# A change to a kernel

A Trainium2 kernel in raw Bass. Each change is traced through the code before it is run; then its result is given, and at the end why.

## The inputs

The reference program's inputs, by name, type and shape:

~~~text
x: float32 [32, 100, 256]
ctx_1024: float32 [32, 361, 256]
L0_attn_Wq_down: float32 [256, 1024]
L0_attn_Wk_down: float32 [256, 1024]
L0_attn_Wv_down: float32 [256, 1024]
L0_attn_Wq_up_c: float32 [64, 8]
L0_attn_Wq_up_e: float32 [64, 8]
L0_attn_Wk_up_c: float32 [64, 8]
L0_attn_Wk_up_e: float32 [64, 8]
L0_attn_Wv_up: float32 [64, 16]
L0_attn_Wc: float32 [256, 256]
L0_xattn_Wq: float32 [256, 256]
L0_xattn_bq: float32 [256]
L0_xattn_Wk: float32 [256, 256]
L0_xattn_bk: float32 [256]
L0_xattn_Wv: float32 [256, 256]
L0_xattn_bv: float32 [256]
L0_xattn_Wo: float32 [256, 256]
L0_xattn_bo: float32 [256]
L0_ffn_gate_w: float32 [64, 256]
L0_ffn_gate_b: float32 [64]
L0_ffn_w1: float32 [64, 176, 256]
L0_ffn_w2: float32 [64, 256, 176]
L0_ffn_w3: float32 [64, 176, 256]
L0_ffn_ws1: float32 [352, 256]
L0_ffn_ws2: float32 [256, 352]
L0_ffn_ws3: float32 [352, 256]
L1_attn_Wq: float32 [256, 256]
L1_attn_bq: float32 [256]
L1_attn_Wk: float32 [256, 256]
L1_attn_bk: float32 [256]
L1_attn_Wv: float32 [256, 256]
L1_attn_bv: float32 [256]
L1_attn_Wo: float32 [256, 256]
L1_attn_bo: float32 [256]
L1_xattn_Wqkv: float32 [768, 256]
L1_xattn_Wout: float32 [256, 256]
L1_xattn_b_out: float32 [256]
L1_xattn_Wgate: float32 [256, 256]
L1_xattn_b_gate: float32 [256]
L1_xattn_gamma: float32 [256]
L1_xattn_beta: float32 [256]
L1_ffn_norm1_w: float32 [256]
L1_ffn_w1: float32 [1024, 256]
L1_ffn_act_scale: float32 [1]
L1_ffn_act_bias: float32 [1]
L1_ffn_norm2_w: float32 [1024]
L1_ffn_w2: float32 [256, 1024]
~~~

## The kernel

This version passes the check below. Parts that the changes do not touch are left out, as marked.

~~~python
from contextlib import ExitStack
import numpy as np
import concourse.bass as bass
from concourse import mybir
F32 = mybir.dt.float32
F32R = mybir.dt.float32r
BF16 = mybir.dt.bfloat16
U32 = mybir.dt.uint32
ALU = mybir.AluOpType
ACT = mybir.ActivationFunctionType
AXIS_X = mybir.AxisListType.X
T = 100
D = 256
P = 128
KC = D // P
# ... lines 16 to 22 left out
LEAD = 4
# ... lines 24 to 26 left out
    def before(i, u, j=0, steps=1):
# ... lines 28 to 37 left out
        self.eng, self.sem, self.i, self.per_iter, self.k = eng, sem, i, per_iter, 0
# ... lines 39 to 41 left out
    def wait(self, back=0):
# ... lines 43 to 45 left out
class Store:
# ... lines 47 to 51 left out
    def sb(self, name, shape, dt=F32):
        return self.ctx.enter_context(self.nc.sbuf_tensor(f"{self.stage}_{name}", shape, dt))
    def ps(self, name, shape, dt=F32):
        return self.ctx.enter_context(self.nc.psum_tensor(f"{self.stage}_{name}", shape, dt))
    def sem(self, name):
        self.semaphores.append(self.nc.alloc_semaphore(f"{self.stage}_{name}"))
        return self.semaphores[-1]
# ... lines 59 to 82 left out
        self.wk = self.keep("wk", [P, KC, D], w["L0_xattn_Wk"].rearrange(kp, p=P))
        self.wq = self.keep("wq", [P, KC, D], w["L0_xattn_Wq"].rearrange(kp, p=P))
        self.wv = self.keep("wv", [P, KC, D], w["L0_xattn_Wv"].rearrange(kp, p=P))
        self.wo = self.keep("wo", [P, KC, D], w["L0_xattn_Wo"].rearrange(kp, p=P))
        self.bq, self.bk, self.bv = (self.keep(n, [P, KC], w["L0_xattn_" + n]) for n in ("bq", "bk", "bv"))
        self.bo = self.keep("bo", [T, D], w["L0_xattn_bo"].to_broadcast([T, D]))
        self.ident = self.keep("ident", [P, P], w["ident"])
        self.v_bd = [self.keep(f"v_bd{k}", [P, 4, 96], w["v_ones"]) for k in range(2)]
# ... lines 91 to 94 left out
        self.ident = self.keep("ident", [P, P], w["ident"])
# ... lines 96 to 102 left out
        self.earlier = self.keep("earlier", [P, P], w["earlier"])
# ... lines 104 to 106 left out
        self.ident = self.keep("ident", [P, P], w["ident"])
# ... lines 108 to 114 left out
        self.wv = self.keep("wv", [P, KC, D], w["L1_wvT"].rearrange(kp, p=P))
        self.wo = self.keep("wo", [P, KC, D], w["L1_woT"].rearrange(kp, p=P))
        self.b_col = self.keep("b_col", [P, 2 * KC], w["L1_bqk_col"])
        self.bv = self.keep("bv", [T, D], w["L1_bv"].to_broadcast([T, D]))
        self.bo = self.keep("bo", [T, D], w["L1_bo"].to_broadcast([T, D]))
        self.ident = self.keep("ident", [P, P], w["ident"])
# ... lines 121 to 131 left out
        self.wq, self.wk, self.wv = (self.keep(n, [P, KC, D], wqkv[:, :, k * D:(k + 1) * D]) for k, n in enumerate(("wq", "wk", "wv")))
# ... lines 133 to 140 left out
        self.ident = self.keep("ident", [P, P], w["ident"])
# ... lines 142 to 155 left out
        self.ident = self.keep("ident", [P, P], w["ident"])
class Norm:
    def __init__(self, s, nc, rows=T, tag="", lots=None):
        lots = lots or s.U
        self.U = s.U
        self.nc, self.rows = nc, rows
# ... lines 162 to 168 left out
        self.var_ready = s.sem(tag + "var_ready")
# ... lines 170 to 193 left out
def self_attention(nc, NB, x_in, x_out, w, later_weights):
# ... lines 195 to 197 left out
    with ExitStack() as ctx:
# ... lines 199 to 203 left out
        wv = s.sb("wv", [P, KC, D])
# ... lines 205 to 207 left out
        ident = s.sb("ident", [P, P])
# ... lines 209 to 213 left out
        x_t = s.sb("x_t", [T, 2, D])
        x_res = s.sb("x_res", [T, 2, D])
        xT = s.sb("xT", [P, 2, KC, T])
# ... lines 217 to 226 left out
        yT = s.sb("yT", [P, KC, T])
# ... lines 228 to 245 left out
        x_turned, xT_ready = s.sem("x_turned"), s.sem("xT_ready")
        qk_done, roped, copied, summed = (s.sem(n) for n in ("qk_done", "roped", "copied", "summed"))
        kq_turned, kqT_ready = s.sem("kq_turned"), s.sem("kqT_ready")
        scored, masked_ready, max_ready = s.sem("scored"), s.sem("masked_ready"), s.sem("max_ready")
        q2_turned, q2_ready = s.sem("q2_turned"), s.sem("q2_ready")
        shifted, exp_ready = s.sem("shifted"), s.sem("exp_ready")
        v_done, v_ready = s.sem("v_done"), s.sem("v_ready")
        av_done, oT_ready = s.sem("av_done"), s.sem("oT_ready")
        y_turned, rec_ready, y_ready = s.sem("y_turned"), s.sem("rec_ready"), s.sem("y_ready")
        yT_turned, yT_ready, o_done, r_ready = (s.sem(n) for n in ("yT_turned", "yT_ready", "o_done", "r_ready"))
# ... lines 256 to 259 left out
        with nc.Block() as block:
# ... lines 261 to 301 left out
            def _(pe):
# ... lines 303 to 329 left out
                def turn_rows(b):
                    k = b[1] % 2
                    pe.wait_ge(x_loaded[k], loads_of(b, 1))
                    for c in range(KC):
                        last = nc.tensor.transpose(C[0][:, c * T:(c + 1) * T], x_t[:, k, c * P:(c + 1) * P], ident[:T, :T])
                    last.then_inc(x_turned, 1)
# ... lines 336 to 460 left out
            def _(act):
# ... lines 462 to 469 left out
                def queries_out(b):
                    act.wait_ge(q2_turned, at(b, 1, 1))
                    act.wait_ge(shifted, at(later(b, -1), 1, 1))
                    nc.scalar.activation(q2T[:].rearrange("p g t -> p (g t)"), C[1][:, 0:G * T], ACT.Copy).then_inc(q2_ready, 1)
# ... lines 474 to 484 left out
                def y_out(b):
                    act.wait_ge(yT_turned, at(b, 1, 1))
                    act.wait_ge(o_done, at(later(b, -1), 1, 1))
                    nc.scalar.activation(yT[:].rearrange("p c t -> p (c t)"), C[2][:, 0:KC * T], ACT.Copy).then_inc(yT_ready, 1)
                def exponential(b):
                    act.wait_ge(shifted, at(b, 1, 1))
                    act.wait_ge(av_done, at(later(b, -1), 1, 1))
                    nc.scalar.activation(prob[:].rearrange("p (h a) -> p h a", h=HPG), A[:T, :, 0:G * T], ACT.Exp,
                                         scale=EXP_SCALE).then_inc(exp_ready, 1)
                def values_out(b):
                    k = b[1] % 2
                    act.wait_ge(v_done, at(b, 1, 1))
                    act.wait_ge(av_done, at(later(b, -2), 1, 1))
                    nc.scalar.activation(v1[:, k, :, 0:DH], C[0][:T, 2 * T:2 * T + D].rearrange("p (h d) -> p h d", d=DH),
                                         ACT.Copy).then_inc(v_ready, 1)
                def rows_out(b):
                    k = b[1] % 2
                    act.wait_ge(x_turned, at(b, 1, 1))
                    act.wait_ge(v_done, at(later(b, -2), 1, 1))
                    nc.scalar.activation(xT[:, k].rearrange("p c t -> p (c t)"), C[0][:, 0:KC * T], ACT.Copy).then_inc(xT_ready, 1)
                def kq_out(b, half):
# ... lines 506 to 508 left out
                    nc.scalar.activation(kqT[:, k, 2 * half:2 * half + 2, :].rearrange("p j a -> p (j a)"), C[1 + half][:, 0:4 * T],
                                         ACT.Copy).then_inc(kqT_ready, 1)
                def body(b, has):
                    if has(0):
                        queries_out(b)
# ... lines 514 to 521 left out
                    if has(3):
                        act.wait_ge(x_turned, at(later(b, 3), 1, 1))
                    if has(1):
                        values_out(later(b, 1))
                    if has(3):
                        rows_out(later(b, 3))
# ... lines 528 to 532 left out
            def _(pool):
                for sem, per in ((summed, 1), (o_rstd_ready, 1)):
                    pool.sem_inc(sem, per * LEAD)
# ... lines 536 to 559 left out
            def _(dve):
# ... lines 561 to 564 left out
                for sem, per in ((roped, 1), (masked_ready, 1), (max_ready, 1), (rec_ready, 1), (y_ready, 1), (r_ready, 1), (o_stats_ready, 1), (o_mv_ready, 1),
                                 (o_var_ready, 1), (out_ready, 1)):
                    dve.sem_inc(sem, per * LEAD)
# ... lines 568 to 572 left out
                fused_out(2, wv[:])
                dve.wait_ge(up_in, 32)
                dve.wait_ge(w_in, W_ALL)
                nc.vector.tensor_copy(identb[:], ident[:T, :T])
                nc.vector.tensor_copy(causal[:], causalf[:]).then_inc(const_ready, 1)
                def rope(b):
# ... lines 579 to 581 left out
                    for dst, table in ((rot_c, cos), (rot_s, sin)):
                        last = nc.vector.tensor_tensor(dst[:], src, table[:].unsqueeze(1).to_broadcast([T, 2 * HEADS, E2]), ALU.mult)
                    last.then_inc(roped, 1)
                def mask(b):
                    dve.wait_ge(scored, at(b, 1, 1))
                    dve.wait_ge(max_ready, at(later(b, -1), 1, 1))
                    nc.vector.tensor_tensor(masked[:].rearrange("p h (j t) -> p h j t", t=T), A[:T, :, 0:G * T].rearrange("p h (j t) -> p h j t", t=T),
                                            later_keys[:].unsqueeze(1).unsqueeze(1).to_broadcast([T, HPG, G, T]), ALU.add).then_inc(masked_ready, 1)
                def maxima(b):
# ... lines 591 to 593 left out
                    nc.vector.tensor_reduce(kq[:, k, 1, :, DH:DH + 1].rearrange("p (j h) o -> p j (h o)", j=G),
                                            masked[:].rearrange("p h (j t) -> p j h t", t=T),
                                            axis=AXIS_X, op=ALU.max).then_inc(max_ready, 1)
                def divide(b):
                    dve.wait_ge(y_turned, at(b, 1, 1))
                    heads = C[3][:T, :].rearrange("p (h d) -> p h d", d=32)
                    nc.vector.reciprocal(rec[:].unsqueeze(2), heads[:, :, DH:DH + 1]).then_inc(rec_ready, 1)
                    dve.wait_ge(rec_ready, at(b, 1, 1))
                    dve.wait_ge(yT_turned, at(later(b, -1), 1, 1))
                    nc.vector.tensor_tensor(y[:].rearrange("p (h d) -> p h d", d=DH), heads[:, :, 0:DH],
                                            rec[:].unsqueeze(2).to_broadcast([T, HEADS, DH]), ALU.mult).then_inc(y_ready, 1)
                def add_residual(b):
                    k = b[1] % 2
                    dve.wait_ge(o_done, at(b, 1, 1))
                    dve.wait_ge(res_loaded[k], loads_of(b, 1))
                    dve.wait_ge(out_ready, at(later(b, -1), 1, 1))
                    nc.vector.tensor_tensor(r[:], C[2][:T, 0:D], x_res[:, k, :], ALU.add).then_inc(r_ready, 1)
                    dve.wait_ge(r_ready, at(b, 1, 1))
# ... lines 612 to 637 left out
def cross_attention_strided(nc, NB, x_in, x_out, w, src_len, slot_rows, contrib, held):
    NH = 8
    HD = D // NH
    KPH = -(-src_len // NH)
    KFULL = src_len - (KPH - 1) * NH
    assert KFULL == 1
    SLOT = 64
    PAIRS = NH // 2
    PW = 2 * (HD + 1)
    LANES = 4
    SLOT_ROWS, PART_ROWS = 2, 5
    with held.ctx:
        s = held.s
        wq = held.wq
        wk = held.wk
        wv = held.wv
        wo = held.wo
        bq = held.bq
        bk = held.bk
        bv = held.bv
        bo = held.bo
        ident = held.ident
        x_t = s.sb("x_t", [T, 2, D])
        x_res = s.sb("x_res", [T, 2, D])
        x_bo = s.sb("x_bo", [T, 2, D])
# ... lines 663 to 669 stand in the diff
        pT = s.sb("pT", [P, PAIRS, T])
        rec = s.sb("rec", [T, PAIRS, 2])
        y = s.sb("y", [T, D])
        yT = s.sb("yT", [P, KC, T])
        r = s.sb("r", [T, 2, D])
        x_o = s.sb("x_o", [T, 2, D])
        stats = s.sb("stats", [T, 6])
        mv = s.sb("mv", [T, 2, 2])
        var = s.sb("var", [T, 1])
        rstd = s.sb("rstd", [T, 2, 1])
        power = s.sb("power", [T, 1])
# ... lines 681 to 696 stand in the diff
        y_turned, yT_ready, o_done, xbo_ready, r_ready = (s.sem(n) for n in ("y_turned", "yT_ready", "o_done", "xbo_ready", "r_ready"))
        stats_ready, mv_ready, var_ready, rstd_ready, out_ready = (s.sem(n) for n in ("stats_ready", "mv_ready", "var_ready", "rstd_ready", "out_ready"))
# ... lines 699 to 704 stand in the diff
            return prob[:, k].rearrange("t (g r) s -> t r g s", r=LANES)[:, :, :, lo:hi]
# ... lines 706 to 712 stand in the diff
                for k in range(2):
                    sp.sem_inc(stored[k], 16)
                slots = slot_rows.rearrange("(n p r) d -> n p (r d)", p=P, r=SLOT_ROWS)
                parts = contrib.rearrange("(n p r) d -> n p (r d)", p=P, r=PART_ROWS)
                def rows(b):
                    k = b[1] % 2
                    sp.wait_ge(x_turned, at(b, 1, -1))
                    sp.dma_start(x_t[:, k, :], x_in[number(b)]).then_inc(x_loaded[k], 16)
                def context(b):
                    k = b[1] % 2
                    sp.wait_ge(v_done, at(b, 1, -1))
                    sp.dma_start(ctxT[:, k].rearrange("p k h s -> p k (h s)"), w["ctxT"][number(b)]).then_inc(ctx_loaded[k], 16)
# ... lines 725 to 749 left out
                    if has(-2):
                        store(later(b, -2))
                periods(sp, NB, FIRST, LAST, REACH, body)
                for k in range(2):
                    sp.wait_ge(stored[k], 16 * (NB // 2) + 16)
# ... lines 755 to 785 stand in the diff
                    pe.wait_ge(xT_ready, at(b, 1, 1))
                    pe.wait_ge(q_ready, at(b, 1, 0))
                    pe.wait_ge(v_ready, at(b, 1, 0))
                    for g in range(KC):
                        for c in range(KC):
                            last = nc.tensor.matmul(QV[:, g * T:(g + 1) * T], wq[:, c, g * P:(g + 1) * P], xT[:, k, c, :],
                                                    start=(c == 0), stop=(c == KC - 1))
                    last.then_inc(q_done, 1)
                def values(b):
                    k = b[1] % 2
# ... lines 796 to 818 stand in the diff
                    k = b[1] % 2
                    pe.wait_ge(prob_ready, at(b, 1, 1))
                    pe.wait_ge(pT_ready, at(b, 1, 0))
                    for p in range(PAIRS):
                        last = nc.tensor.transpose(PT[:, p * T:(p + 1) * T], prob[:, k, 2 * p:2 * p + 2, :].rearrange("t h s -> t (h s)"), ident[:T, :T])
                    last.then_inc(p_turned, 1)
                def mix(b):
# ... lines 826 to 864 stand in the diff
                        mix(b)
# ... lines 866 to 872 stand in the diff
                def exponentials(b):
                    k = b[1] % 2
# ... lines 875 to 895 stand in the diff
                    for g in range(KC):
                        last = nc.scalar.activation(qT[:, g, :], QV[:, g * T:(g + 1) * T], ACT.Identity, bias=bq[:, g:g + 1])
                    last.then_inc(q_ready, 1)
                def values_out(b):
                    k = b[1] % 2
                    act.wait_ge(v_done, at(b, 1, 1))
                    act.wait_ge(av_done, at(later(b, -2), 1, 1))
                    v = QV[:, KC * T:KC * T + D].rearrange("p (n f) -> p n f", f=2 * HD)
                    nc.scalar.activation(v_bd[k][0:KPH, :, 0:HD], v[0:KPH, :, 0:HD], ACT.Copy)
# ... lines 905 to 920 stand in the diff
            def _(pool):
                for sem in (xbo_ready, rstd_ready):
                    pool.sem_inc(sem, LEAD)
                nc.gpsimd.memset(zero[:], 0.0).then_inc(zero_set, 1)
                nc.gpsimd.memset(ln_eps[:], LN_EPS)
# ... lines 926 to 929 left out
                def add_bias(b):
                    k = b[1] % 2
                    pool.wait_ge(res_loaded[k], loads_of(b, 1))
                    pool.wait_ge(r_ready, at(later(b, -2), 1, 1))
                    nc.gpsimd.tensor_tensor(x_bo[:, k, :], x_res[:, k, :], bo[:], ALU.add).then_inc(xbo_ready, 1)
                def root(b):
                    k = b[1] % 2
                    pool.wait_ge(var_ready, at(b, 1, 1))
                    pool.wait_ge(out_ready, at(later(b, -2), 1, 1))
                    nc.gpsimd.tensor_tensor(rstd[:, k, :], var[:], power[:], ALU.pow).then_inc(rstd_ready, 1)
                def body(b, has):
                    if has(0):
                        add_bias(b)
                    if has(-1):
                        root(later(b, -1))
# ... lines 945 to 951 stand in the diff
                dve.wait_ge(power_set, 1)
                dve.wait_ge(w_in, W_ALL)
                def maxima(b):
                    dve.wait_ge(scored, at(b, 1, 1))
                    dve.wait_ge(less_ready, at(b, 1, 0))
                    nc.vector.tensor_reduce(smax[:], scores(0, KPH - 1), axis=AXIS_X, op=ALU.max).then_inc(first_max, 1)
                    dve.wait_ge(first_max, at(b, 1, 1))
                    nc.vector.tensor_tensor(smax[:, 0, 0:1], smax[:, 0, 0:1], S[:T, 0, KPH - 1:KPH], ALU.max).then_inc(max_ready, 1)
                def less(b):
                    k = b[1] % 2
                    dve.wait_ge(max_ready, at(b, 1, 1))
                    dve.wait_ge(p_turned, at(later(b, -2), 1, 1))
                    nc.vector.tensor_tensor(of_lanes(k, 0, KPH - 1), scores(0, KPH - 1),
# ... lines 965 to 973 stand in the diff
                    nc.vector.tensor_copy(pT[:].rearrange("p n t -> p (n t)"), PT[:, 0:PAIRS * T]).then_inc(pT_ready, 1)
                def finish(b):
                    k = b[1] % 2
                    dve.wait_ge(rstd_ready, at(b, 1, 1))
                    dve.wait_ge(stored[k], 16 * (b[1] // 2) + 16 + b[0] * 16)
                    nc.vector.tensor_scalar(x_o[:, k, :], r[:, k, :], mv[:, k, 0:1], rstd[:, k, :], ALU.subtract, ALU.mult).then_inc(out_ready, 1)
                def residual(b):
                    k = b[1] % 2
# ... lines 982 to 988 stand in the diff
                    dve.wait_ge(mv_ready, at(b, 1, 0))
                    nc.vector.bn_stats(stats[:], r[:, k, :]).then_inc(stats_ready, 1)
                    dve.wait_ge(stats_ready, at(b, 1, 1))
                    dve.wait_ge(out_ready, at(later(b, -2), 1, 1))
                    nc.vector.memset(spare[:], 0.0)
                    nc.vector.bn_aggr(mv[:, k, :], stats[:]).then_inc(mv_ready, 1)
                    dve.wait_ge(mv_ready, at(b, 1, 1))
                    dve.wait_ge(rstd_ready, at(b, 1, 0))
                    nc.vector.tensor_tensor(var[:], mv[:, k, 1:2], ln_eps[:], ALU.add).then_inc(var_ready, 1)
                def divide(b):
                    dve.wait_ge(av_done, at(b, 1, 1))
                    dve.wait_ge(y_ready, at(b, 1, 0))
                    nc.vector.reciprocal(rec[:], products()[:, :, :, HD]).then_inc(rec_ready, 1)
                    dve.wait_ge(rec_ready, at(b, 1, 1))
                    dve.wait_ge(y_turned, at(b, 1, 0))
                    nc.vector.tensor_tensor(y[:].rearrange("t (n two c) -> t n two c", two=2, c=HD), products()[:, :, :, 0:HD],
                                            rec[:].unsqueeze(3).to_broadcast([T, PAIRS, 2, HD]), ALU.mult).then_inc(y_ready, 1)
                def body(b, has):
                    if has(0):
                        maxima(b)
# ... lines 1009 to 1020 stand in the diff
                periods(dve, NB, FIRST, LAST, REACH, body)
EXPERTS = 64
TOPK = 6
CAP = 128
# ... lines 1025 to 1030 left out
ROW = D + 16
NOWHERE = 1048576.0
def route(nc, NB, x_in, w, slot_rows, xz, held, ffn):
    NT = NB * T // P
    M = FS // HC
    with held.ctx:
# ... lines 1037 to 1042 left out
        ident = held.ident
        earlier = held.earlier
# ... lines 1045 to 1047 left out
        x_t = s.sb("x_t", [P, 2, D])
        x_again = s.sb("x_again", [P, 2, ROW])
        xT = s.sb("xT", [P, 2, KC, P])
# ... lines 1051 to 1073 left out
        TX, GL, RK, Z = (s.ps(n, [P, 512]) for n in ("TX", "GL", "RK", "Z"))
        H1 = [s.ps(f"H1_{k}", [P, 512]) for k in range(2)]
        H3 = [s.ps(f"H3_{k}", [P, 512]) for k in range(2)]
# ... lines 1077 to 1079 left out
        x_turned, xT_ready, gated, up_done, ranked, z_done = (s.sem(n) for n in ("x_turned", "xT_ready", "gated", "up_done", "ranked", "z_done"))
        nmax_ready, e_ready, rec_ready, biased_ready, top_ready, index_ready = (s.sem(n) for n in (
            "nmax_ready", "e_ready", "rec_ready", "biased_ready", "top_ready", "index_ready"))
# ... lines 1083 to 1097 left out
        with nc.Block() as block:
            @block.sync
            def _(sp):
                def rows(b):
                    k = b[1] % 2
                    sp.wait_ge(x_turned, at(b, 1, -1))
                    sp.dma_start(x_t[:, k, :], x_tiles[number(b)]).then_inc(x_loaded[k], 16)
                def again(b):
                    k = b[1] % 2
                    sp.wait_ge(scattered[k], loads_of(later(b, -2), TOPK))
# ... lines 1108 to 1127 left out
            def _(pe):
                for sem in (x_turned, gated, up_done, ranked, z_done):
                    pe.sem_inc(sem, LEAD)
# ... lines 1131 to 1133 left out
                def turn_rows(b):
                    k = b[1] % 2
                    pe.wait_ge(x_loaded[k], loads_of(b, 1))
                    pe.wait_ge(xT_ready, at(b, 1, 0))
                    for c in range(KC):
                        last = nc.tensor.transpose(TX[:, c * P:(c + 1) * P], x_t[:, k, c * P:(c + 1) * P], ident[:])
                    last.then_inc(x_turned, 1)
                def logits(b):
                    k = b[1] % 2
                    pe.wait_ge(xT_ready, at(b, 1, 1))
                    pe.wait_ge(e_ready, at(b, 1, 0))
                    for c in range(KC):
                        last = nc.tensor.matmul(GL[:, 0:EXPERTS], xT[:, k, c, :], gate[:, c, :], start=(c == 0), stop=(c == KC - 1))
                    last.then_inc(gated, 1)
                def up(b):
                    k = b[1] % 2
                    pe.wait_ge(hT_ready, at(later(b, -2), 1, 1))
                    for bank, ws in ((H1[k], ws1), (H3[k], ws3)):
                        for m in range(M):
                            for c in range(KC):
                                last = nc.tensor.matmul(bank[:HC, m * P:(m + 1) * P], ws[:, c, m * HC:(m + 1) * HC], xT[:, k, c, :],
# ... lines 1155 to 1169 left out
                def body(b, has):
# ... lines 1171 to 1178 left out
                    if has(2):
                        turn_rows(later(b, 2))
# ... lines 1181 to 1184 left out
            def _(act):
                for sem in (xT_ready, e_ready, th_ready):
                    act.sem_inc(sem, LEAD)
                def rows_out(b):
                    k = b[1] % 2
                    act.wait_ge(x_turned, at(b, 1, 1))
                    act.wait_ge(up_done, at(later(b, -2), 1, 1))
                    nc.scalar.activation(xT[:, k].rearrange("p c t -> p (c t)"), TX[:, 0:KC * P], ACT.Copy).then_inc(xT_ready, 1)
                def exponentials(b):
                    k = b[1] % 2
                    act.wait_ge(nmax_ready, at(b, 1, 1))
                    act.wait_ge(rec_ready, at(b, 1, 0))
                    act.wait_ge(picked_ready, at(later(b, -2), 1, 1))
                    nc.scalar.activation(e[:, k, :], GL[:, 0:EXPERTS], ACT.Exp, bias=nmax[:], accum_out=esum[:]).then_inc(e_ready, 1)
# ... lines 1199 to 1384 left out
def experts(nc, NB, w, slot_rows, contrib, held):
    with held.ctx:
        s, U = held.s, held.s.U
        done, before = counts(U)
        ident, choice_no, expert = held.ident, held.choice_no, held.expert
        w13 = s.sb("w13", [P, U, KC, 2 * FE])
        w2 = s.sb("w2", [HC, U, 2, D])
        x_t = s.sb("x_t", [P, U, ROW])
# ... lines 1393 to 1397 left out
        xT = s.sb("xT", [P, U, KC, P])
# ... lines 1399 to 1407 left out
        x_turned, up_done, h_turned, y_done = s.sem("x_turned"), s.sem("up_done"), s.sem("h_turned"), s.sem("y_done")
        xT_ready, th_ready, y_ready = s.sem("xT_ready"), s.sem("th_ready"), s.sem("y_ready")
# ... lines 1410 to 1537 left out
def linear_attention(nc, NB, xz, contrib, x_out, held):
# ... lines 1539 to 1543 left out
    with held.ctx:
        s = held.s
        wqk = held.wqk
        wv = held.wv
        wo = held.wo
        b_col = held.b_col
        b_half = s.sb("b_half", [P, 2 * KC])
        bv = held.bv
        bo = held.bo
        ident = held.ident
# ... lines 1554 to 1556 left out
        rows = s.sb("rows", [T, 2, 2, TOPK, D])
# ... lines 1558 to 1560 left out
        x_bo = s.sb("x_bo", [T, 2, 2, D])
        xT = s.sb("xT", [P, KC, W2T])
# ... lines 1563 to 1580 left out
        yT = s.sb("yT", [P, KC, W2T])
# ... lines 1582 to 1601 left out
        stats_ready, mv_ready, var_ready, rstd_ready = (s.sem(n) for n in ("stats_ready", "mv_ready", "var_ready", "rstd_ready"))
        x3_ready, kept, nmean_ready, shift_ready, x_turned, xT_ready = (s.sem(n) for n in ("x3_ready", "kept", "nmean_ready", "shift_ready", "x_turned", "xT_ready"))
        qk_done, th_ready, qk_ready, qke_ready = (s.sem(n) for n in ("qk_done", "th_ready", "qk_ready", "qke_ready"))
        v_done, v_ready, qk_turned, tok_ready = (s.sem(n) for n in ("v_done", "v_ready", "qk_turned", "tok_ready"))
# ... lines 1606 to 1608 left out
        esummed, rec_ready, comp_ready, vc_ready = (s.sem(n) for n in ("esummed", "rec_ready", "comp_ready", "vc_ready"))
        kv_done, kv_ready, attended, g_ready, y_ready = (s.sem(n) for n in ("kv_done", "kv_ready", "attended", "g_ready", "y_ready"))
        y_turned, yT_ready, o_done, r_ready, out_ready = (s.sem(n) for n in ("y_turned", "yT_ready", "o_done", "r_ready", "out_ready"))
# ... lines 1612 to 1626 left out
        with nc.Block() as block:
# ... lines 1628 to 1707 left out
            def _(pe):
# ... lines 1709 to 1713 left out
                def turn_rows(b):
                    k = b[1] % 2
                    pe.wait_ge(x3_ready, at(b, 1, 1))
                    pe.wait_ge(tok_ready, at(later(b, -1), 2, 2))
                    for c in range(KC):
                        for two in range(2):
                            o = c * W2T + two * T
                            last = nc.tensor.transpose(X[0][:, o:o + T], x_3[:, k, two, c * P:(c + 1) * P], ident[:T, :T])
                    last.then_inc(x_turned, 1)
# ... lines 1723 to 1855 left out
            def _(act):
# ... lines 1857 to 1860 left out
                def normalise(b):
# ... lines 1862 to 1865 left out
                    for two in range(2):
                        last = nc.scalar.activation(x_3[:, k, two, :], acc[:, k, two, :], ACT.Identity, scale=rstd[:, two:two + 1],
                                                    bias=shift[:, two:two + 1])
                    last.then_inc(x3_ready, 1)
                def finish(b):
# ... lines 1871 to 1873 left out
                    for two in range(2):
                        last = nc.scalar.activation(x_o[:, k, two, :], r[:, k, two, :], ACT.Identity, scale=rstd[:, 2 + two:3 + two],
                                                    bias=shift[:, 2 + two:3 + two])
                    last.then_inc(out_ready, 1)
                def rows_out(b):
                    act.wait_ge(x_turned, at(b, 1, 1))
                    act.wait_ge(v_done, at(later(b, -1), 1, 1))
                    nc.scalar.activation(xT[:].rearrange("p c t -> p (c t)"), X[0][:, 0:KC * W2T], ACT.Copy).then_inc(xT_ready, 1)
# ... lines 1882 to 2090 left out
def cross_attention(nc, NB, x_in, x_out, w, src_len, held):
# ... lines 2092 to 2100 left out
    with held.ctx:
        s = held.s
        wq = held.wq
        wk = held.wk
        wv = held.wv
# ... lines 2106 to 2117 left out
        ident = held.ident
# ... lines 2119 to 2131 left out
        yT = s.sb("yT", [P, KC, T])
# ... lines 2133 to 2146 left out
        nothing = s.sb("nothing", [ROWS, LOTS])
# ... lines 2148 to 2162 left out
        stats_ready, mv_ready, var_ready, rstd_ready, shift_ready, normed = (s.sem(n) for n in (
# ... lines 2164 to 2167 left out
        scored, max_ready = s.sem("scored"), s.sem("max_ready")
# ... lines 2169 to 2171 left out
        v_done, v_ready = s.sem("v_done"), s.sem("v_ready")
        av_done, oT_ready = s.sem("av_done"), s.sem("oT_ready")
        y_turned, rec_ready, y_ready = s.sem("y_turned"), s.sem("rec_ready"), s.sem("y_ready")
        yT_turned, yT_ready, o_done = s.sem("yT_turned"), s.sem("yT_ready"), s.sem("o_done")
        less_ready, dg_ready, th_ready, dif_ready, r_ready = (s.sem(n) for n in ("less_ready", "dg_ready", "th_ready", "dif_ready", "r_ready"))
# ... lines 2177 to 2182 left out
        with nc.Block() as block:
# ... lines 2184 to 2216 left out
            def _(pe):
# ... lines 2218 to 2229 left out
                def turn_rows(b):
                    k = b[1] % 2
                    pe.wait_ge(normed, at(b, 1, 1))
                    for c in range(KC):
                        if c == 0:
                            pe.wait_ge(kqT_ready, at(later(b, -1), G, G))
                        else:
                            pe.wait_ge(dg_ready, at(later(b, -4), 1, 1))
                        for n in range(LOTS):
                            o = n * STEP if n < NCH else src_len
                            last = nc.tensor.transpose(C[1 + c][:, o:o + ROWS], rows_n[:, k, n, c * P:(c + 1) * P], ident[:ROWS, :ROWS])
                        last.then_inc(turned, 1)
# ... lines 2242 to 2407 left out
            def _(act):
# ... lines 2409 to 2414 left out
                def queries_out(b):
                    act.wait_ge(q2_turned, at(b, 1, 1))
                    act.wait_ge(shifted, at(later(b, -1), NCH, NCH))
                    nc.scalar.activation(q2T[:].rearrange("p g t -> p (g t)"), C[0][:, 0:G * T], ACT.Copy).then_inc(q2_ready, 1)
                def rows_out(b):
                    k = b[1] % 2
                    act.wait_ge(v_done, at(later(b, -2), 2, 2))
                    for c in range(KC):
                        act.wait_ge(turned, at(b, KC, c + 1))
                        nc.scalar.activation(rows_T[:, k, c, :], C[1 + c][:, 0:WIDE], ACT.Identity,
                                             scale=gamma[:, c:c + 1], bias=beta[:, c:c + 1]).then_inc(rowsT_ready, 1)
# ... lines 2426 to 2429 left out
                def normalise(b):
# ... lines 2431 to 2433 left out
                    for n in range(LOTS):
                        last = nc.scalar.activation(rows_n[:, k, n, :], rows_t[:, k, n, :], ACT.Identity, scale=rstd[:, n:n + 1],
                                                    bias=shift[:, n:n + 1])
# ... lines 2437 to 2686 left out
        ident = held.ident
        identb = s.sb("identb", [P, P], BF16)
        x_t = s.sb("x_t", [P, 2, D])
# ... lines 2690 to 2727 left out
        x_turned, xiT_ready, h_done = (s.sem(n) for n in ("x_turned", "xiT_ready", "h_done"))
        h_turned, hiT_ready, y_done = (s.sem(n) for n in ("h_turned", "hiT_ready", "y_done"))
        r_ready, o_stats_ready, o_mv_ready, o_var_ready, o_rstd_ready, out_ready = (s.sem(n) for n in (
            "r_ready", "o_stats_ready", "o_mv_ready", "o_var_ready", "o_rstd_ready", "out_ready"))
# ... lines 2732 to 3009 left out
def at(b, per, nth):
    i, off = b
    return i * (2 * per) + ((off + LEAD) * per + nth)
def later(b, d):
    return (b[0], b[1] + d)
def loads_of(b, dmas):
    i, off = b
    return i * (16 * dmas) + 16 * dmas * (off // 2 + 1)
def periods(eng, NB, first, last, reach, body, lo=2):
# ... lines 3019 to 3030 left out
    NB = x.shape[0]
# ... lines 3032 to 3066 left out
    bias = (np.exp(-dist * np.float32(0.1)) - dist * np.float32(0.05)).astype(np.float64)
# ... lines 3068 to 3080 left out
    bias = position_bias(T, src_len)
# ... lines 3082 to 3095 left out
    keys = -(-src_len // 8)
# ... lines 3097 to 3109 left out
        for head in range(2):
# ... lines 3111 to 3153 left out
~~~

## The check

Each version is built for the chip and then run in the instruction-level simulator with its race detector on. The run must end, and the outputs must be finite and agree with the reference within bounds. A version can fail by a data race, a semaphore race, a deadlock, NaN or inf, wrong values, a read of memory that it has not written, or a refusal by the build. The simulator fills memory that was never written with NaN and refuses most reads of bytes that still belong to an earlier tile. The race detector takes semaphore waits and drains, with what follows from them, as order. Queue order serves between TensorE's matmuls and transposes, except in the row-tile case below; on another engine it does not order a compute instruction's write after an earlier compute instruction's read, whatever the distance. It also counts as data races, when nothing orders them, two engines on one PSUM bank and 32-partition quadrant, reads included; two matmuls from different row tiles of one tiling mode into one bank and quadrant; and two Pool instructions in which different Q7 cores both read or both write the same 16 partitions, the cores being counted from each operand's start partition. A wait on an engine's compute instruction covers its earlier compute instructions. Most reads of SBUF or PSUM bytes last written under another tensor's name are refused, padding included.

## Change 1, to the kernel above

~~~diff
--- before.py
+++ after.py
@@ -663,7 +663,7 @@
         xT = s.sb("xT", [P, 2, KC, T])
         ctxT = s.sb("ctxT", [P, 2, KC, NH, SLOT])
         qT = s.sb("qT", [P, KC, T])
-        kT = s.sb("kT", [P, KC, NH, KPH])
+        kT = s.sb("kT", [P, KC, KPH])
         v_bd = held.v_bd
         smax = s.sb("smax", [T, LANES, KC])
         prob = s.sb("prob", [T, 2, NH, SLOT])
@@ -681,16 +681,15 @@
         ln_eps = s.sb("ln_eps", [T, 1])
         spare = s.sb("spare", [T, 1])
         zero = s.sb("zero", [P, PART_ROWS * D])
-        K0, K1, QV = (s.ps(n, [P, 512]) for n in ("K0", "K1", "QV"))
+        KT, AV, QV = (s.ps(n, [P, 512]) for n in ("KT", "AV", "QV"))
         S = s.ps("S", [P, LANES, 512])
         PT = s.ps("PT", [P, 512])
-        K = (K0, K1)
         w_in = held.w_in
         zero_set, const_ready, power_set = (s.sem(n) for n in ("zero_set", "const_ready", "power_set"))
         x_loaded, res_loaded, ctx_loaded, stored = ([s.sem(f"{n}{k}") for k in range(2)] for n in (
             "x_loaded", "res_loaded", "ctx_loaded", "stored"))
         zeroed = s.sem("tables_zeroed")
-        x_turned, xT_ready, k_done, k0_ready, k1_ready = (s.sem(n) for n in ("x_turned", "xT_ready", "k_done", "k0_ready", "k1_ready"))
+        x_turned, xT_ready, k_done, k_ready = (s.sem(n) for n in ("x_turned", "xT_ready", "k_done", "k_ready"))
         q_done, q_ready, v_done, v_ready = (s.sem(n) for n in ("q_done", "q_ready", "v_done", "v_ready"))
         scored, first_max, max_ready, less_ready, prob_ready = (s.sem(n) for n in ("scored", "first_max", "max_ready", "less_ready", "prob_ready"))
         p_turned, pT_ready, av_done, rec_ready, y_ready = (s.sem(n) for n in ("p_turned", "pT_ready", "av_done", "rec_ready", "y_ready"))
@@ -699,6 +698,7 @@
         W_ALL = held.all_in()
         SC = float(1.0 / np.sqrt(np.float32(HD)))
         FIRST, LAST, REACH = -3, 2, 3
+        BESIDE = P
         def number(b):
             return b[0] * 2 + b[1]
         def of_lanes(k, lo, hi):
@@ -706,7 +706,7 @@
         def scores(lo, hi):
             return S[:T, :, 0:KC * KPH].rearrange("t r (g s) -> t r g s", s=KPH)[:, :, :, lo:hi]
         def products():
-            return K0[:T, 0:PAIRS * PW].rearrange("t (n two c) -> t n two c", two=2, c=HD + 1)
+            return AV[:T, 0:PAIRS * PW].rearrange("t (n two c) -> t n two c", two=2, c=HD + 1)
         with nc.Block() as block:
             @block.sync
             def _(sp):
@@ -755,31 +755,28 @@
                 sp.wait_ge(zeroed, 16 * (slots.shape[0] + parts.shape[0]))
             @block.tensor
             def _(pe):
-                for sem in (x_turned, q_done, v_done, scored, p_turned, av_done, y_turned, o_done):
+                for sem in (x_turned, k_done, q_done, v_done, scored, p_turned, av_done, y_turned, o_done):
                     pe.sem_inc(sem, LEAD)
-                pe.sem_inc(k_done, KC * LEAD)
                 pe.wait_ge(w_in, W_ALL)
                 pe.wait_ge(const_ready, 1)
                 def turn_rows(b):
                     k = b[1] % 2
                     pe.wait_ge(x_loaded[k], loads_of(b, 1))
-                    pe.wait_ge(less_ready, at(later(b, -2), 1, 1))
                     pe.wait_ge(xT_ready, at(later(b, -1), 1, 1))
-                    pe.wait_ge(yT_ready, at(later(b, -4), 1, 1))
                     for c in range(KC):
-                        last = nc.tensor.transpose(S[:, 3, c * T:(c + 1) * T], x_t[:, k, c * P:(c + 1) * P], ident[:T, :T])
+                        o = BESIDE + c * T
+                        last = nc.tensor.transpose(S[:, 3, o:o + T], x_t[:, k, c * P:(c + 1) * P], ident[:T, :T])
                     last.then_inc(x_turned, 1)
-                def keys(b, g):
-                    k = b[1] % 2
-                    if g == 0:
-                        pe.wait_ge(ctx_loaded[k], loads_of(b, 1))
-                        pe.wait_ge(k0_ready, at(b, 1, 0))
-                        pe.wait_ge(y_ready, at(later(b, -2), 1, 1))
-                    else:
-                        pe.wait_ge(k1_ready, at(b, 1, 0))
-                    for c in range(KC):
-                        last = nc.tensor.matmul(K[g][:, 0:NH * KPH], wk[:, c, g * P:(g + 1) * P], ctxT[:, k, c, :, 0:KPH],
-                                                start=(c == 0), stop=(c == KC - 1))
+                def keys(b):
+                    k = b[1] % 2
+                    pe.wait_ge(ctx_loaded[k], loads_of(b, 1))
+                    pe.wait_ge(k_ready, at(b, 1, 0))
+                    for g in range(KC):
+                        for c in range(KC):
+                            for lane in range(LANES):
+                                head = LANES * g + lane
+                                last = nc.tensor.matmul(KT[HD * lane:HD * (lane + 1), g * KPH:(g + 1) * KPH], wk[:, c, HD * head:HD * (head + 1)],
+                                                        ctxT[:, k, c, head, 0:KPH], start=(c == 0), stop=(c == KC - 1))
                     last.then_inc(k_done, 1)
                 def queries(b):
                     k = b[1] % 2
@@ -796,23 +793,20 @@
                     pe.wait_ge(q_ready, at(b, 1, 1))
                     for p in range(PAIRS):
                         for c in range(KC):
-                            o = KC * T + p * 2 * HD
-                            last = nc.tensor.matmul(QV[:, o:o + 2 * HD], ctxT[:, k, c, 2 * p:2 * p + 2, :].rearrange("p h s -> p (h s)"),
-                                                    wv[:, c, 2 * HD * p:2 * HD * (p + 1)], start=(c == 0), stop=(c == KC - 1))
+                            for two in range(2):
+                                head = 2 * p + two
+                                o = KC * T + head * HD
+                                last = nc.tensor.matmul(QV[SLOT * two:SLOT * two + KPH, o:o + HD], ctxT[:, k, c, head, 0:KPH],
+                                                        wv[:, c, HD * head:HD * (head + 1)], start=(c == 0), stop=(c == KC - 1))
                     last.then_inc(v_done, 1)
                 def score(b):
-                    pe.wait_ge(k0_ready, at(b, 1, 1))
-                    pe.wait_ge(k1_ready, at(b, 1, 1))
+                    pe.wait_ge(k_ready, at(b, 1, 1))
                     pe.wait_ge(q_ready, at(b, 1, 1))
-                    if b[1] + 1 < NB:
-                        pe.wait_ge(xT_ready, at(later(b, 1), 1, 1))
-                    pe.wait_ge(yT_ready, at(later(b, -2), 1, 1))
-                    pe.wait_ge(r_ready, at(later(b, -2), 1, 1))
                     pe.wait_ge(less_ready, at(b, 1, 0))
                     for g in range(KC):
                         for lane in range(LANES):
                             rows = slice(32 * lane, 32 * lane + 32)
-                            last = nc.tensor.matmul(S[:T, lane, g * KPH:(g + 1) * KPH], qT[rows, g, :], kT[rows, g, LANES * g + lane, :],
+                            last = nc.tensor.matmul(S[:T, lane, g * KPH:(g + 1) * KPH], qT[rows, g, :], kT[rows, g, :],
                                                     start=True, stop=True)
                     last.then_inc(scored, 1)
                 def turn_prob(b):
@@ -826,39 +820,38 @@
                     k = b[1] % 2
                     pe.wait_ge(pT_ready, at(b, 1, 1))
                     pe.wait_ge(v_ready, at(b, 1, 1))
-                    if b[1] + 1 < NB:
-                        pe.wait_ge(k0_ready, at(later(b, 1), 1, 1))
+                    pe.wait_ge(y_ready, at(later(b, -1), 1, 1))
                     for p in range(PAIRS):
-                        last = nc.tensor.matmul(K0[:T, p * PW:(p + 1) * PW], pT[:, p, :], v_bd[k][:, p, 0:PW], start=True, stop=True)
+                        last = nc.tensor.matmul(AV[:T, p * PW:(p + 1) * PW], pT[:, p, :], v_bd[k][:, p, 0:PW], start=True, stop=True)
                     last.then_inc(av_done, 1)
                 def turn_y(b):
                     pe.wait_ge(y_ready, at(b, 1, 1))
-                    if b[1] + 1 < NB:
-                        pe.wait_ge(less_ready, at(later(b, 1), 1, 1))
+                    pe.wait_ge(yT_ready, at(later(b, -1), 1, 1))
                     for c in range(KC):
-                        last = nc.tensor.transpose(S[:, 2, c * T:(c + 1) * T], y[:, c * P:(c + 1) * P], ident[:T, :T])
+                        o = BESIDE + c * T
+                        last = nc.tensor.transpose(S[:, 2, o:o + T], y[:, c * P:(c + 1) * P], ident[:T, :T])
                     last.then_inc(y_turned, 1)
                 def project_out(b):
                     pe.wait_ge(yT_ready, at(b, 1, 1))
+                    pe.wait_ge(r_ready, at(later(b, -1), 1, 1))
                     for c in range(KC):
-                        last = nc.tensor.matmul(S[:T, 1, 0:D], yT[:, c, :], wo[:, c, :], start=(c == 0), stop=(c == KC - 1))
+                        last = nc.tensor.matmul(S[:T, 1, BESIDE:BESIDE + D], yT[:, c, :], wo[:, c, :], start=(c == 0), stop=(c == KC - 1))
                     last.then_inc(o_done, 1)
                 def body(b, has):
                     if has(0):
                         score(b)
                     if has(1):
-                        keys(later(b, 1), 0)
-                        keys(later(b, 1), 1)
+                        keys(later(b, 1))
                     if has(-1):
                         turn_y(later(b, -1))
                     if has(2):
                         turn_rows(later(b, 2))
-                    if has(0):
-                        turn_prob(b)
                     if has(1):
                         queries(later(b, 1))
                     if has(-1):
                         project_out(later(b, -1))
+                    if has(0):
+                        turn_prob(b)
                     if has(1):
                         values(later(b, 1))
                     if has(0):
@@ -866,7 +859,7 @@
                 periods(pe, NB, FIRST, LAST, REACH, body)
             @block.scalar
             def _(act):
-                for sem in (xT_ready, k0_ready, q_ready, v_ready, prob_ready, yT_ready):
+                for sem in (xT_ready, q_ready, v_ready, prob_ready, yT_ready):
                     act.sem_inc(sem, LEAD)
                 act.wait_ge(w_in, W_ALL)
                 act.wait_ge(const_ready, 1)
@@ -875,21 +868,17 @@
                     act.wait_ge(less_ready, at(b, 1, 1))
                     nc.scalar.activation(prob[:, k, :, 0:KPH - 1], prob[:, k, :, 0:KPH - 1], ACT.Exp, scale=SC)
                     nc.scalar.activation(prob[:, k, 0, KPH - 1:KPH], prob[:, k, 0, KPH - 1:KPH], ACT.Exp, scale=SC).then_inc(prob_ready, 1)
-                def keys_out(b):
-                    act.wait_ge(k_done, at(b, KC, 1))
-                    act.wait_ge(scored, at(later(b, -1), 1, 1))
-                    nc.scalar.activation(kT[:, 0].rearrange("p h s -> p (h s)"), K0[:, 0:NH * KPH], ACT.Identity, bias=bk[:, 0:1]).then_inc(k0_ready, 1)
                 def y_out(b):
                     act.wait_ge(y_turned, at(b, 1, 1))
                     act.wait_ge(o_done, at(later(b, -1), 1, 1))
                     for g in range(KC):
-                        last = nc.scalar.activation(yT[:, g, :], S[:, 2, g * T:(g + 1) * T], ACT.Identity, bias=bv[:, g:g + 1])
+                        last = nc.scalar.activation(yT[:, g, :], S[:, 2, BESIDE + g * T:BESIDE + (g + 1) * T], ACT.Identity, bias=bv[:, g:g + 1])
                     last.then_inc(yT_ready, 1)
                 def rows_out(b):
                     k = b[1] % 2
                     act.wait_ge(x_turned, at(b, 1, 1))
                     act.wait_ge(q_done, at(later(b, -2), 1, 1))
-                    nc.scalar.activation(xT[:, k].rearrange("p c t -> p (c t)"), S[:, 3, 0:KC * T], ACT.Copy).then_inc(xT_ready, 1)
+                    nc.scalar.activation(xT[:, k].rearrange("p c t -> p (c t)"), S[:, 3, BESIDE:BESIDE + KC * T], ACT.Copy).then_inc(xT_ready, 1)
                 def queries_out(b):
                     act.wait_ge(q_done, at(b, 1, 1))
                     act.wait_ge(scored, at(later(b, -1), 1, 1))
@@ -905,16 +894,15 @@
                     nc.scalar.activation(v_bd[k][SLOT:SLOT + KPH, :, HD + 1:2 * HD + 1], v[SLOT:SLOT + KPH, :, HD:2 * HD],
                                          ACT.Copy).then_inc(v_ready, 1)
                 def body(b, has):
-                    if has(0):
-                        exponentials(b)
-                    if has(1):
-                        keys_out(later(b, 1))
                     if has(-1):
                         y_out(later(b, -1))
+                    if has(0):
+                        exponentials(b)
+                    if has(1):
+                        queries_out(later(b, 1))
                     if has(2):
                         rows_out(later(b, 2))
                     if has(1):
-                        queries_out(later(b, 1))
                         values_out(later(b, 1))
                 periods(act, NB, FIRST, LAST, REACH, body)
             @block.gpsimd
@@ -945,7 +933,7 @@
                 periods(pool, NB, FIRST, LAST, REACH, body)
             @block.vector
             def _(dve):
-                for sem in (k1_ready, first_max, max_ready, less_ready, pT_ready, rec_ready, y_ready, r_ready, stats_ready, mv_ready, var_ready,
+                for sem in (k_ready, first_max, max_ready, less_ready, pT_ready, rec_ready, y_ready, r_ready, stats_ready, mv_ready, var_ready,
                             out_ready):
                     dve.sem_inc(sem, LEAD)
                 dve.wait_ge(const_ready, 1)
@@ -965,9 +953,10 @@
                                             smax[:].unsqueeze(3).to_broadcast([T, LANES, KC, KPH - 1]), ALU.subtract)
                     nc.vector.tensor_tensor(prob[:, k, 0, KPH - 1:KPH], S[:T, 0, KPH - 1:KPH], smax[:, 0, 0:1], ALU.subtract).then_inc(less_ready, 1)
                 def keys_out(b):
-                    dve.wait_ge(k_done, at(b, KC, 2))
+                    dve.wait_ge(k_done, at(b, 1, 1))
                     dve.wait_ge(scored, at(later(b, -1), 1, 1))
-                    nc.vector.tensor_scalar(kT[:, 1].rearrange("p h s -> p (h s)"), K1[:, 0:NH * KPH], bk[:, 1:2], None, ALU.add).then_inc(k1_ready, 1)
+                    nc.vector.tensor_tensor(kT[:], KT[:, 0:KC * KPH].rearrange("p (g s) -> p g s", s=KPH),
+                                            bk[:].unsqueeze(2).to_broadcast([P, KC, KPH]), ALU.add).then_inc(k_ready, 1)
                 def prob_out(b):
                     dve.wait_ge(p_turned, at(b, 1, 1))
                     dve.wait_ge(av_done, at(b, 1, 0))
@@ -982,7 +971,7 @@
                     dve.wait_ge(o_done, at(b, 1, 1))
                     dve.wait_ge(xbo_ready, at(b, 1, 1))
                     dve.wait_ge(out_ready, at(later(b, -2), 1, 1))
-                    nc.vector.tensor_tensor(r[:, k, :], S[:T, 1, 0:D], x_bo[:, k, :], ALU.add).then_inc(r_ready, 1)
+                    nc.vector.tensor_tensor(r[:, k, :], S[:T, 1, BESIDE:BESIDE + D], x_bo[:, k, :], ALU.add).then_inc(r_ready, 1)
                 def moments(b):
                     k = b[1] % 2
                     dve.wait_ge(r_ready, at(b, 1, 1))
@@ -1009,12 +998,13 @@
                         less(b)
                     if has(1):
                         keys_out(later(b, 1))
-                    if has(0):
-                        prob_out(b)
                     if has(-2):
                         finish(later(b, -2))
                     if has(-1):
                         residual(later(b, -1))
+                    if has(0):
+                        prob_out(b)
+                    if has(-1):
                         moments(later(b, -1))
                     if has(0):
                         divide(b)
~~~

### Trace

1. The diff in order, without judgement.
   - `kT` shrinks from `[P, KC, NH, KPH]` to `[P, KC, KPH]`.
   - Banks `K0`, `K1` become `KT`, `AV`; `k0_ready` and `k1_ready` become `k_ready`.
   - `BESIDE = P` = 128 is new; `products()` reads `AV`.
   - PE: `k_done` is preset by LEAD. `turn_rows` writes S bank 3 at columns 128:328 and loses its `less_ready` and `yT_ready` waits.
   - PE: `keys` writes 32-partition column tiles of `KT`. `values` is split per head. `score` loses its `xT_ready`, `yT_ready` and `r_ready` waits.
   - PE: `mix` waits `y_ready` of b-1. `turn_y` writes bank 2 at 128:328 and loses `less_ready` of b+1. `project_out` writes bank 1 at 128:384 and gains an `r_ready` wait. The body is reordered.
   - ACT: `keys_out` is gone, the S reads move to BESIDE, and the body is reordered.
   - DVE: one `keys_out` for both g, `residual` reads at BESIDE, and the body is reordered.

2. Space. KC = 2. PSUM holds KT, AV, QV, four S banks and PT, which is 3 + 4 + 1 = 8 banks, as before. `kT` gets smaller, so SBUF does not grow.

3. Do the new columns overlap the scores? Scores take 0:KC*KPH. The constant SLOT = 64 with `SLOT + KPH` as a row bound gives KPH at most 64, so scores end by column 128. The transposes use 128:328 and the projection 128:384. The bytes are disjoint inside each 512-column bank.

4. Keys. For g = 0, c = 0, lanes 0 to 3 write partitions 0:32, 32:64, 64:96 and 96:128 with `start=True`; c = 1 then accumulates. Could one lane's start clear another's partial sum? The Trainium skill's PSUM page gives the cleared region as the bank times the quadrants written, and each lane has its own quadrant. The g = 1 groups start after both c passes of g = 0. The output starts 0/32/64/96 are allowed column tiles. Head `4g + lane` lands on rows 32*lane of `kT[:, g]`, which is what `score` reads with `qT[rows, g, :]`. The values match.

5. Values. Heads two = 0 and 1 write partitions 0:KPH and 64:64+KPH, in separate quadrants, so interleaved c accumulation is safe. Columns `KC*T + head*HD` match `v[0:KPH, :, 0:HD]` and `v[SLOT:SLOT + KPH, :, HD:2*HD]`. The unwritten rows KPH:64 are not read by the printed copies.

6. DVE `keys_out`: `tensor_tensor` with one PSUM input and one broadcast SBUF input is within the engine's rules. Output and inputs have shape [P, 2, KPH]. Its write to `kT` waits `scored` of b-1, and `keys(b+1)` waits `at(b+1,1,0)`, which is `k_ready(b)`. Bank KT is handed over in both directions.

7. AV. `mix(b)` waits `y_ready(b-1)`, after both DVE reads of AV in `divide(b-1)`. DVE reads again only after `av_done(b)`. Ordered.

8. Does the order deadlock? For middle trip b, PE goes `score(b)`, `keys(b+1)`, `turn_y(b-1)`, `turn_rows(b+2)`, `queries(b+1)`, `project_out(b-1)`, `turn_prob(b)`, `values(b+1)`, `mix(b)`.
   - ACT begins with `y_out(b-1)`, fed by `turn_y(b-1)`, then `exponentials(b)`, fed by `less(b)`.
   - DVE meets `residual(b-1)` before `prob_out(b)`; PE issues `project_out(b-1)` before `turn_prob(b)`.
   - `finish(b-2)` needs Pool's `root(b-2)` from trip b-1, fed by `moments(b-2)` of that trip.
   - No cycle shows. At trip -3 only b+3 work exists, and at the last trip only b-2 work, so both ends follow the same pairing.

9. Question: does anything hold `turn_rows(b+2)` behind the DVE reads of bank 3 in `maxima(b)` and `less(b)`? `scores(...)` reads `S[:T, :, ...]`, all four lanes, so bank 3 on partitions 0:100. `less` reads the same. `turn_rows` writes `S[:, 3, o:o + T]`, bank 3 on all four quadrants. Separate columns do not help: the check counts bank and quadrant, and the skill's PSUM page reports collisions even at disjoint columns.

10. Values for trip b = (0,0), turning batch 2. `at(b,1,nth)` = 2i + off + 4 + nth.
    - `score(0)` completes and raises `scored` to 5; DVE may begin `maxima(0)`.
    - `keys(1)` waits `k_ready` at 5, i.e. keys_out(0), issued on DVE in trip -1, and ctx rows.
    - `turn_y(-1)` is absent at the first trip.
    - `turn_rows(2)` waits `x_loaded[0]` for batch 2 and `xT_ready` at `at((0,1),1,1)` = 6, which ACT raised in trip -1.
    - None of these comes after `less(0)`, whose `less_ready` would be 5. The old line `pe.wait_ge(less_ready, at(later(b, -2), 1, 1))` named exactly that value and is removed.
    PE's write to bank 3 and DVE's read are unordered.

11. Could a middle trip be covered by the extra `turn_y(b-1)`? It waits `y_ready(b-1)`, raised by `divide(b-1)` in DVE trip b-1, before `maxima(b)`. It also waits `yT_ready(b-2)`. Neither implies `less(b)`. So `turn_y(b-1)` itself writes bank 2 while `maxima(b)` may read it, since its `less_ready` wait is gone too.

12. Other pairs. ACT's `rows_out(b+2)` reads bank 3 after `x_turned(b+2)`; body order puts `exponentials(b)` with `less_ready(b)` before it, so that one closes. `score(b)` against `rows_out(b+1)` stays open: ACT issues `queries_out(b)` before `rows_out(b+1)`, and `q_ready(b)` does not cover the later copy; the `xT_ready` wait was dropped. `score(b)` writing bank 1 against `residual(b-2)` closes: that residual precedes `less(b-1)` on DVE, and `score(b)` waits `less_ready(b-1)`.

13. Weighing: tile shapes, key layout, accumulation and queue progress hold. The separation by columns leaves PE and DVE on one S bank and the same quadrants with no wait between them, from the first trip with batch 2, and again for bank 2. The forecast is a PSUM bank conflict reported as a data race, met before any value is compared.

Verdict before the run: it fails with a data race (chance of passing: 4 in 100).

### Result

The version failed with a data race.

~~~text
PsumBankConflict: PSUM bank conflict (core 0): PE WRITE(xs_S) and the earlier Activation READ(xs_S) both use PSUM bank 6, partitions 0-31, and nothing orders them: the earlier instruction is Activation instruction #295 and engine PE is only synchronized with Activation instructions through #294.
Prior Instruction I-3015 : ACT Activation wait:S[xs_q_done]>=4 out=[dt.float32@xs_xT_set+200:[[400, 128], [1, 200]]] in=[dt.float32@xs_S_set+1664:[[2048, 128], [1, 200]], 0, 1, 0] func=ActivationFunctionType.Copy  update:S[xs_xT_ready]++1
Current Instruction I-2404 :  PE Matmult out=[dt.float32@xs_S_set+1536:[[2048, 100], [1, 46]]] in=[dt.float32@xs_kT_set+8832:[[92, 32], [1, 46]], dt.float32@xs_qT_set+19200:[[200, 32], [1, 100]]] start_tensor_calc=True stop_tensor_calc=True tile_size=(32, 128) tile_position=(96, 0) 
~~~

## Trying a fix

Step 12 found it: ACT #295 is `rows_out(1)`, reading S at 1664; PE's `score(0)` write at 1536 is synchronized only through #294, `queries_out(0)`. Restore `score`'s `xT_ready` wait; steps 9 to 11 likewise require the `less_ready` waits in `turn_rows` and `turn_y`.

~~~diff
--- before.py
+++ after.py
@@ -763,4 +763,5 @@
                     k = b[1] % 2
                     pe.wait_ge(x_loaded[k], loads_of(b, 1))
+                    pe.wait_ge(less_ready, at(later(b, -2), 1, 1))
                     pe.wait_ge(xT_ready, at(later(b, -1), 1, 1))
                     for c in range(KC):
@@ -803,4 +804,6 @@
                     pe.wait_ge(k_ready, at(b, 1, 1))
                     pe.wait_ge(q_ready, at(b, 1, 1))
+                    if b[1] + 1 < NB:
+                        pe.wait_ge(xT_ready, at(later(b, 1), 1, 1))
                     pe.wait_ge(less_ready, at(b, 1, 0))
                     for g in range(KC):
@@ -827,4 +830,6 @@
                 def turn_y(b):
                     pe.wait_ge(y_ready, at(b, 1, 1))
+                    if b[1] + 1 < NB:
+                        pe.wait_ge(less_ready, at(later(b, 1), 1, 1))
                     pe.wait_ge(yT_ready, at(later(b, -1), 1, 1))
                     for c in range(KC):
~~~

Each score now follows the copy out of bank 3, and both transposes follow the score reads of `less(b)`. `project_out(b-1)` follows through `yT_ready`; `residual(b-2)` is covered because `mix(b-1)` waits for the later `prob_out(b-1)`. The waits name work of the previous trip or the start of this one, so no cycle appears. A left-out loop boundary or a hidden fault in the new tiles remains the risk; passing is likely. Chance of passing: 87 in 100.

The patched version passed the check.

The pass confirms that the three restored waits together suffice; no run tried one alone, and the patched version was not run on a chip. By the code they cure the fault: `score` follows the bank 3 copy, and both transposes follow `less`. The overlap of those transposes with the DVE score reads is given up; the new key layout and the `BESIDE` columns stay, and the other waits stay dropped.

## Why change 1 failed

The deciding rule, from the check's text, is bank and 32-partition quadrant; disjoint columns do not help. Before the change, `pe.wait_ge(xT_ready, at(later(b, 1), 1, 1))` in `score` protected the pair. A run on a chip would be harmed if the two overlap: the Trainium skill's PSUM page measured a TensorE write against a ScalarE read as `PSUM_COLLISION`, with mostly wrong data for readers (this kernel on a chip: not run).

The trace in hindsight. The forecast was right. Step 9 set the deciding rule, and step 12 named the reported pair. Step 13 put first "PE and DVE on one S bank"; the message reports PE and ACT.

Step 12 is false in "that residual precedes `less(b-1)` on DVE": in trip b-1 `less(b-1)` comes first. The pair closes because `prob_out(b-1)` follows `residual(b-2)`, and `mix(b-1)` waits its `pT_ready` before `score(b)`. Step 12's "so that one closes" holds only for the DVE reads of trip b: in the failing version `score(b+1)` does not wait `xT_ready` of b+2, so `maxima(b+1)` may read bank 3 while `rows_out(b+2)` reads it. The restored wait in `score` orders that pair too.

Step 8's "only b+3 work exists" rests on the left-out `periods`. The races of steps 10 and 11 follow from the code, but no message reports them; the patched version closes both with the `less_ready` waits. No deadlock was met, before the conflict or in the patched run.

To carry over. When a change places another product beside existing columns of a PSUM bank or drops waits, list every engine's access to that bank per quadrant and find, for each pair of accesses on two engines, two reads included, the waits that order them. A wait on an instruction does not cover the ones that its engine issues after it.
